# A change to a kernel

A Trainium2 kernel in raw Bass. Each change is traced through the code before it is run; then its result is given, and at the end why.

## The inputs

From the reference program:

~~~python
kernel_name = 'mk_xattn_ffn_d4_seqx_r8_81bec6'
~~~

The reference program's inputs, by name, type and shape:

~~~text
x: float32 [32, 128, 128]
ctx_1024: float32 [32, 128, 128]
fside_Bx16_0: float32 [32, 16]
mask_BxS2_if0: int32 [32, 128]
L0_xattn_w_q: float32 [128, 128]
L0_xattn_b_q: float32 [128]
L0_xattn_w_k: float32 [128, 128]
L0_xattn_b_k: float32 [128]
L0_xattn_w_v: float32 [128, 128]
L0_xattn_b_v: float32 [128]
L0_xattn_w_out: float32 [128, 128]
L0_xattn_b_out: float32 [128]
L0_ffn_w_freq_real: float32 [128, 128]
L0_ffn_w_freq_imag: float32 [128, 128]
L0_ffn_bias: float32 [128]
L1_xattn_Wk: float32 [128, 128]
L1_xattn_bk: float32 [128]
L1_xattn_Wv: float32 [128, 128]
L1_xattn_bv: float32 [128]
L1_xattn_Wq: float32 [128, 128]
L1_xattn_bq: float32 [128]
L1_xattn_Woff: float32 [80, 128]
L1_xattn_boff: float32 [80]
L1_xattn_Wo: float32 [128, 128]
L1_xattn_bo: float32 [128]
L1_ffn_gate_w: float32 [8, 128]
L1_ffn_w_up: float32 [8, 384, 128]
L1_ffn_w_down: float32 [8, 128, 192]
L1_ffn_sg_gate: float32 [192, 128]
L1_ffn_sg_up: float32 [192, 128]
L1_ffn_sg_down: float32 [128, 192]
L2_xattn_ln1_w: float32 [128]
L2_xattn_ln1_b: float32 [128]
L2_xattn_ln2_w: float32 [128]
L2_xattn_ln2_b: float32 [128]
L2_xattn_Wq: float32 [128, 1024]
L2_xattn_Wkv: float32 [128, 2048]
L2_xattn_Wout: float32 [1024, 128]
L2_ffn_router_w: float32 [128, 8]
L2_ffn_router_b: float32 [8]
L2_ffn_w1: float32 [8, 128, 1024]
L2_ffn_w2: float32 [8, 512, 128]
L3_xattn_Wq: float32 [128, 128]
L3_xattn_bq: float32 [128]
L3_xattn_Wk: float32 [128, 128]
L3_xattn_bk: float32 [128]
L3_ffn_gate_w: float32 [64, 128]
L3_ffn_gate_bias: float32 [64]
L3_ffn_Wg: float32 [64, 88, 128]
L3_ffn_Wu: float32 [64, 88, 128]
L3_ffn_Wd: float32 [64, 128, 88]
L3_ffn_Sg: float32 [176, 128]
L3_ffn_Su: float32 [176, 128]
L3_ffn_Sd: float32 [128, 176]
~~~

## The kernel

This version passes the check below. Parts that the changes do not touch are left out, as marked.

~~~python
from contextlib import ExitStack
import numpy as np
import concourse.bass as bass
from concourse import mybir
F32 = mybir.dt.float32
BF16 = mybir.dt.bfloat16
I32 = mybir.dt.int32
U16 = mybir.dt.uint16
U32 = mybir.dt.uint32
ALU = mybir.AluOpType
ACT = mybir.ActivationFunctionType
X = mybir.AxisListType.X
ds = bass.ds
P = 128
B = 32
GB = 4
G = B // GB
GT = GB * P
# ... lines 19 to 21 left out
H = 16
# ... lines 23 to 25 left out
    def __init__(self, sem, per, earlier=0):
        self.sem, self.per, self.credit = sem, per, per + 1 + earlier
    def at(self, g, n):
        return g * self.per + (self.credit + n)
# ... lines 30 to 47 left out
def more(g, b):
    return not isinstance(g, int) or g * GB + b < B
# ... lines 50 to 61 left out
    def take(self, n, dt=F32):
        words = n if dt == F32 else (n + 1) // 2
        assert self.used + words <= self.words, (self.used, words, self.words)
        at = self.words - self.used - words if self.from_end else self.used
        v = self.tensor[:, at:at + words]
        self.used += words
        return v if dt == F32 else v.bitcast(dt)
class Core:
    def __init__(self, nc, ctx, dram):
# ... lines 71 to 76 left out
        self.ln_rstd_done = self.counter("ln_rstd_done", 1)
        self.ln_xn_done = self.counter("ln_xn", GB)
        self.ln_turned = self.counter("ln_turned", 2)
        self.ln_copied = self.counter("ln_copied", 2)
# ... lines 81 to 84 left out
    def counter(self, name, per):
        s = Counter(self.sem(name), per)
        self.credits.append(s)
        return s
# ... lines 89 to 100 left out
def layernorm(core, src, start, dst_t, t_scale=None, t_bias=None, taken=False, twice=False, buffers=None):
# ... lines 102 to 163 left out
    def act(a):
        with a.Fori(0, G) as g:
            for half in range(2):
                a.wait_ge(turned.sem, turned.at(g, half + 1))
                out = dst_t[:, ds(g * GT + half * 2 * P, 2 * P)]
# ... lines 169 to 176 left out
def stage_attention0(core, arena, start):
# ... lines 178 to 184 left out
    kT = arena.take(GT)
    qm = [arena.take(GT) for _ in range(GB)]
# ... lines 187 to 191 left out
    nm2 = [arena.take(P, BF16) for _ in range(2)]
    nmT = [arena.take(P, BF16) for _ in range(2)]
    pT = [arena.take(GT) for _ in range(2 * QUADS)]
# ... lines 195 to 238 left out
    def dve(v):
# ... lines 240 to 254 left out
        def split_max(g, b, c):
# ... lines 256 to 258 left out
            parts = nm2[b % 2].rearrange("p (j s h) -> p j s h", s=2, h=H)
            every = n.unsqueeze(1).to_broadcast([P, 4, H])
            c.link(nc.vector.tensor_copy(parts[:, :, 0, :], every))
            nc.vector.tensor_tensor(parts[:, :, 1, :], every, parts[:, :, 0, :], ALU.subtract).then_inc(nms.sem, 1)
# ... lines 263 to 421 left out
def stage_fourier_ffn(core, arena, start):
# ... lines 423 to 428 left out
    xT = arena.take(GT)
# ... lines 430 to 432 left out
    ct = core.counter("f0_ct", 2)
    yd = core.counter("f0_yd", 2)
    xd = core.counter("f0_xd", 2)
    def load(s):
        s.dma_start(w, d["f0_w"]).then_inc(w_in, 16)
    def pool(p):
        fns["pool"](p)
        p.wait_ge(*ln_done)
        with p.Fori(0, G) as g:
            for half in range(2):
                p.wait_ge(yd.sem, yd.at(g, half - 1))
                nc.gpsimd.tensor_copy(xT[:, half * 2 * P:(half + 1) * 2 * P],
                                      xnT[:, ds(g * GT + half * 2 * P, 2 * P)]).then_inc(ct.sem, 1)
    def pe(t):
        fns["pe"](t)
        t.wait_ge(w_in, 16)
        nc.tensor.matmul(bank[4][:, 0:P], wr, cos, start=True, stop=False)
        nc.tensor.matmul(bank[4][:, 0:P], wi, sin, start=False, stop=True)
        nc.tensor.matmul(bank[4][:, P:2 * P], wi, cos, start=True, stop=False)
        nc.tensor.matmul(bank[4][:, P:2 * P], wr, msin, start=False, stop=True).then_inc(pre, 1)
        t.wait_ge(prec, 1)
        nc.tensor.matmul(bank[5][:, 0:P], ab[:, 0:P], cos, start=True, stop=False)
        nc.tensor.matmul(bank[5][:, 0:P], ab[:, P:2 * P], msin, start=False, stop=True).then_inc(pre, 1)
        t.wait_ge(prec, 2)
        with t.Fori(0, G) as g:
            for half in range(2):
                t.wait_ge(ct.sem, ct.at(g, half + 1))
                t.wait_ge(xd.sem, xd.at(g, half - 1))
                for b in range(2):
                    out = bank[2 + half][:, b * P:(b + 1) * P]
                    nc.tensor.matmul(out, xT[:, (half * 2 + b) * P:(half * 2 + b + 1) * P], m, start=True, stop=False)
                    ins = nc.tensor.matmul(out, core.ones_row, core.bias["ffn0"], start=False, stop=True)
                ins.then_inc(yd.sem, 1)
    def act(a):
        fns["act"](a)
        a.wait_ge(pre, 1)
        nc.scalar.activation(ab, bank[4][:, 0:2 * P], ACT.Copy).then_inc(prec, 1)
        a.wait_ge(pre, 2)
        nc.scalar.activation(m, bank[5][:, 0:P], ACT.Copy, scale=1.0 / P).then_inc(prec, 1)
    def dve(v):
        fns["dve"](v)
        with v.Fori(0, G) as g:
            for half in range(2):
                v.wait_ge(yd.sem, yd.at(g, half + 1))
                xs = x[:, ds(g * GT + half * 2 * P, 2 * P)]
                nc.vector.tensor_tensor(xs, xs, bank[2 + half][:, 0:2 * P], ALU.add).then_inc(xd.sem, 1)
                v.wait_ge(xd.sem, xd.at(g, half + 1))
                for b in (2 * half, 2 * half + 1):
                    take_stats(core, g * GB + b)
    return dict(load=load, pool=pool, dve=dve, pe=pe, act=act), [(xd.sem, xd.at(G, 0))]
def run_lagged(step, eng, chain=None, links=0):
    c = lambda g: (Chain(eng, chain, g, links),) if chain else ()
    with eng.Fori(0, G - 2) as g:
        cs = c(g)
        for b in range(2, GB + 2):
            step(g, b, *cs)
        assert not chain or cs[0].n == links + chain.per, (cs[0].n, links, chain.per)
    cs = c(G - 2)
    for b in range(2, 2 * GB + 2):
        step(G - 2, b, *cs)
def stage_attention1(core, arena, start):
    nc, d, bank = core.nc, core.dram, core.bank
    x, xnT, ctxT = core.x, core.xnT, core.ctxT
    NK, DH = 5, P // H
    R = H * NK
    OCTS = R // 8
    NO = GB * OCTS
    MOST = P - 16
    PIECE = H * P
    OWN = 4
    SCALE = 0.5 / DH ** 0.5
    w = arena.take(P + R + 2 * P + P)
    wq, woff, wkv, wo = w[:, 0:P], w[:, P:P + R], w[:, P + R:3 * P + R], w[:, 3 * P + R:4 * P + R]
    vecs = arena.take(2 + R)
    bq, token, ref = vecs[:, 0:1], vecs[:, 1:2], vecs[:, 2:2 + R]
    mask_i = arena.take(B)
    om, ones, slen, rslen = arena.take(B), arena.take(P), arena.take(B), arena.take(B)
    qpT, qn = arena.take(GT), arena.take(GT)
    cT = arena.take(GT)
    t_, n_, m_, ix, i0, dx = (arena.take(GB * R) for _ in range(6))
    w01 = arena.take(GB * R * 2)
# ... lines 514 to 520 stand in the diff
    mxs, sm = arena.take(H), arena.take(H)
    gv = [arena.take(2 * R * DH) for _ in range(2)]
    pv = arena.take(2 * R * DH)
    cxT = arena.take(P)
    places = nc.dram_tensor("a1_places", (GB, R, P), BF16, kind="Internal").ap()
    sampled = [bank[0], bank[1], bank[4], bank[5]]
    q_bank, rows_bank = bank[3], bank[2].bitcast(BF16)
    w_in, set_, pre = core.sem("a1_w_in"), core.sem("a1_set"), core.sem("a1_pre")
    lens = core.sem("a1_lens")
    fns, ln_done = layernorm(core, x, start, dst_t=xnT, taken=True)
    qpj = core.counter("a1_qpj", 1)
    qpc = core.counter("a1_qpc", 1)
    qtn = core.counter("a1_qtn", 2)
    qnc = core.counter("a1_qnc", 2)
    off = core.counter("a1_off", 1)
    offr = core.counter("a1_offr", 1)
    idx = core.counter("a1_idx", 1)
    rtt = core.counter("a1_rtt", GB)
    rtc = core.counter("a1_rtc", GB)
    ct = core.shared_counter("att_ct", GB, G)
    kvp = core.shared_counter("att_pj", GB, G)
    kvh = core.shared_counter("att_qd", GB, G)
    kvd = core.shared_counter("att_kvc", GB, G)
    kvl = core.counter("a1_kvl", 2 * GB)
    kvx = core.counter("a1_kvx", 32 * GB)
    kzero = core.sem("a1_kzero")
    stored = core.counter("a1_stored", 16 * GB)
    landed = [[core.counter(f"a1_landed{i}{k}", 16 * GB // 2) for k in range(NK)] for i in range(2)]
    hot = core.shared_counter("att_ex", GB * OWN, G)
    sq = core.counter("a1_sq", GB * 2 * (NK - OWN))
    hota = core.counter("a1_hota", GB * (NK - OWN))
    gat = core.shared_counter("att_av", NO, G)
    kp = core.shared_counter("att_nat", GB * NK, G)
    gc = core.shared_counter("att_mx", GB * NK, G)
    scd = core.shared_counter("att_nms", GB, G)
    exd = core.shared_counter("att_nmt", GB, G)
    pwd = core.shared_counter("att_qm_p", GB, G)
    awd = core.shared_counter("att_nmc", GB, G)
    vpd = core.shared_counter("att_aon", GB, G)
    cxt = core.shared_counter("att_aoc", GB, G)
    cxc = core.counter("a1_cxc", GB)
    yd = core.shared_counter("att_yd", GB, G)
# ... lines 563 to 569 stand in the diff
        s.dma_start(mask_i.bitcast(I32), d["a1_maskT"]).then_inc(w_in, 16)
    def pool(p):
        for sem, n in start:
            p.wait_ge(sem, n)
        nc.gpsimd.memset(ones, 1.0).then_inc(set_, 1)
        for t in kvs:
            nc.gpsimd.memset(t, 0.0).then_inc(kzero, 1)
        fns["pool"](p)
        def turn_in(g, b):
            p.wait_ge(kvp.sem, kvp.at(g, b - GB + 1))
            at = b % GB * P
            nc.gpsimd.tensor_copy(cT[:, at:at + P], ctxT[:, ds((g * GB + b) * P, P)]).then_inc(ct.sem, 1)
        def split_kv(g, b):
            k4 = parts(b)
            p.wait_ge(kvl.sem, kvl.at(g, 2 * b + 1))
            nc.gpsimd.tensor_tensor(k4[:, 2, 0], kvr, k4[:, 1, 0], ALU.subtract).then_inc(kvl.sem, 1)
        def sample_weights(g, b):
            p.wait_ge(pwd.sem, pwd.at(g, b + 1))
            at = b % GB * 2 * R
            nc.gpsimd.tensor_tensor(aw.rearrange("p (k i h) -> p k i h", i=2, h=H),
                                    w01[:, at:at + 2 * R].rearrange("p (k i h) -> p k i h", i=2, h=H),
                                    pw.rearrange("p (k h) -> p k h", h=H).unsqueeze(2).to_broadcast([P, NK, 2, H]),
                                    ALU.mult).then_inc(awd.sem, 1)
        def weigh_values(g, b):
            p.wait_ge(awd.sem, awd.at(g, b + 1))
            p.wait_ge(gc.sem, gc.at(g, (b + 1) * NK))
            p.wait_ge(cxt.sem, cxt.at(g, b))
            nc.gpsimd.tensor_tensor(pv.rearrange("p (r e) -> p r e", e=DH),
# ... lines 598 to 618 stand in the diff
            s.dma_start(parts(b)[MOST:P - 1, :, 1], parts(b)[MOST + 1:P, :, 0]).then_inc(kvx.sem, 16)
        def spread_places(g, b):
            s.wait_ge(rtc.sem, rtc.at(g, b + 1))
            s.dma_start(places[b % GB], rT[b % 2][0:R]).then_inc(stored.sem, 16)
            s.wait_ge(stored.sem, stored.at(g, 16 * (b + 1)))
            for k in range(NK):
                s.wait_ge(gat.sem, gat.at(g, (b - 2) * OCTS + 2 * (k + 1)))
                s.dma_start(hots[b % 2][:, k * PIECE:(k + 1) * PIECE],
# ... lines 627 to 638 stand in the diff
        for n in range(2, B):
            step(n // GB, n % GB)
    def pe(t):
        fns["pe"](t)
        t.wait_ge(w_in, 48)
        t.wait_ge(set_, 1)
        t.wait_ge(pre, 1)
        nc.tensor.matmul(bank[7][:, 0:B], ones, om, start=True, stop=True).then_inc(lens, 1)
        t.wait_ge(lens, 2)
        t.wait_ge(*ln_done)
        def project_q(g, b):
            t.wait_ge(qnc.sem, qnc.at(g, (b - 2) // 2 + 1))
            nc.tensor.matmul(q_bank, wq, xnT[:, ds((g * GB + b) * P, GT)], start=True, stop=True).then_inc(qpj.sem, 1)
        def offsets(g, b):
            t.wait_ge(qpc.sem, qpc.at(g, b // GB + 1))
            for i in range(GB):
                out = q_bank[:, i * R:(i + 1) * R]
                nc.tensor.matmul(out, qpT[:, i * P:(i + 1) * P], woff, start=True, stop=False)
                ins = nc.tensor.matmul(out, core.ones_row, core.bias["a1_off"], start=False, stop=True)
            ins.then_inc(off.sem, 1)
        def turn_q(g, b):
            t.wait_ge(qpc.sem, qpc.at(g, b // GB + 1))
            t.wait_ge(offr.sem, offr.at(g, b // GB + 1))
            for i in (b % GB, b % GB + 1):
                ins = nc.tensor.transpose(q_bank[:, i * P:(i + 1) * P], qpT[:, i * P:(i + 1) * P], core.ident)
            ins.then_inc(qtn.sem, 1)
        def project_kv(g, b):
            t.wait_ge(ct.sem, ct.at(g, b + 1))
            t.wait_ge(kvd.sem, kvd.at(g, b))
            out, at = bank[6][:, 0:2 * P], b % GB * P
            nc.tensor.matmul(out, cT[:, at:at + P], wkv, start=True, stop=False)
            nc.tensor.matmul(out, core.ones_row, core.bias["a1_kv"], start=False, stop=True).then_inc(kvp.sem, 1)
        def turn_rows(g, b):
            t.wait_ge(idx.sem, idx.at(g, b // GB + 1))
            t.wait_ge(rtc.sem, rtc.at(g, b))
            nc.tensor.transpose(rows_bank[0:R, b % 2 * P:(b % 2 + 1) * P], rows[:, b % GB * R:(b % GB + 1) * R],
                                core.ident_b).then_inc(rtt.sem, 1)
        def sample(g, n):
            b, m = divmod(n, OCTS)
            c = b * NK + m // 2
            if m == 0:
                t.wait_ge(kvx.sem, kvx.at(g, 32 * (b + 1)))
            if m % 2 == 0:
                t.wait_ge(gc.sem, gc.at(g, c - 3))
                k = m // 2
                if k < OWN:
# ... lines 685 to 691 stand in the diff
                for s in range(3):
                    ins = nc.tensor.matmul(sampled[c % 4][:, h * 4 * DH:(h + 1) * 4 * DH],
                                           hots[b % 2][:, at:at + P],
                                           k5[:, s, :, :, h * DH:(h + 1) * DH], start=s == 0, stop=s == 2)
            ins.then_inc(gat.sem, 1)
        def sum_ctx(g, b):
            t.wait_ge(vpd.sem, vpd.at(g, b + 1))
            t.wait_ge(cxc.sem, cxc.at(g, b))
            t.wait_ge(xd.sem, xd.at(g, b))
            for r in range(2 * NK):
                ins = nc.tensor.matmul(bank[7][:, 0:P], pv[:, r * P:(r + 1) * P], core.ident,
                                       start=r == 0, stop=r == 2 * NK - 1)
            ins.then_inc(cxt.sem, 1)
        def project_out(g, b):
            t.wait_ge(cxc.sem, cxc.at(g, b + 1))
            nc.tensor.matmul(bank[7][:, P:2 * P], cxT, wo, start=True, stop=False)
            nc.tensor.matmul(bank[7][:, P:2 * P], core.ones_row, core.bias["a1_out"], start=False, stop=True) \
                .then_inc(yd.sem, 1)
        def step(g, b):
            if not more(g, b):
                sum_ctx(g, b - 2)
                project_out(g, b - 2)
# ... lines 714 to 721 stand in the diff
                    project_out(g, b - 2)
                if m == 4 and b % 2 == 0 and more(g, b + 2):
                    turn_q(g, b + 2)
                if m == 5 and more(g, b + 2):
                    turn_rows(g, b + 2)
                if m == 6 and b % GB == 0 and more(g, b + 4):
                    project_q(g, b + 4)
                if m == 8 and b % GB == 0 and more(g, b + 4):
                    offsets(g, b + 4)
# ... lines 731 to 736 stand in the diff
        step(0, 0)
        step(0, 1)
        run_lagged(step, t)
# ... lines 740 to 746 stand in the diff
        def copy_qn(g, b):
            a.wait_ge(qtn.sem, qtn.at(g, b // 2 + 1))
            a.wait_ge(kp.sem, kp.at(g, (b - 2) * NK))
            at = slice(b % GB * P, (b % GB + 2) * P)
            nc.scalar.activation(qn[:, at], q_bank[:, at], ACT.Copy).then_inc(qnc.sem, 1)
        def copy_rows(g, b):
            a.wait_ge(rtt.sem, rtt.at(g, b + 1))
            a.wait_ge(stored.sem, stored.at(g, 16 * (b - 1)))
            nc.scalar.activation(rT[b % 2][0:R], rows_bank[0:R, b % 2 * P:(b % 2 + 1) * P], ACT.Copy) \
# ... lines 756 to 762 stand in the diff
            nc.scalar.activation(parts(b)[:, 1, 0], kvr, ACT.Copy).then_inc(kvl.sem, 1)
        def halves(b, k, half):
            at = k * PIECE + half * (PIECE // 2)
            return hots[b % 2][:, at:at + PIECE // 2]
        def squares(g, b, k, half):
            if half == 0:
                a.wait_ge(landed[b % 2][k].sem, landed[b % 2][k].at(g, 16 * (b // 2 + 1)))
            nc.scalar.activation(halves(b, k, half), halves(b, k, half), ACT.Square, bias=token, scale=-1.0) \
                .then_inc(sq.sem, 1)
        def hits(g, b, k, half):
            a.wait_ge(sq.sem, sq.at(g, 2 * (b * (NK - OWN) + k - OWN) + half + 1))
            ins = nc.scalar.activation(halves(b, k, half), halves(b, k, half), ACT.Relu, bias=ones[:, 0:1], scale=-1.0)
            if half == 1:
                ins.then_inc(hota.sem, 1)
        def copy_values(g, b, k):
            c = b * NK + k
            a.wait_ge(kp.sem, kp.at(g, c + 1))
            a.wait_ge(vpd.sem, vpd.at(g, b - 1))
            nc.scalar.activation(gv[b % 2][:, k * 2 * P:(k + 1) * 2 * P].rearrange("p (i h e) -> p i h e", i=2, h=H),
                                 sampled[c % 4].rearrange("p (h i v e) -> p i h v e", h=H, i=2, v=2)[:, :, :, 1, :],
                                 ACT.Copy).then_inc(gc.sem, 1)
        def exps(g, b):
            a.wait_ge(scd.sem, scd.at(g, b + 1))
            nc.scalar.activation(ee, sc, ACT.Exp, scale=SCALE).then_inc(exd.sem, 1)
        def copy_ctx(g, b):
            a.wait_ge(cxt.sem, cxt.at(g, b + 1))
            a.wait_ge(yd.sem, yd.at(g, b))
            nc.scalar.activation(cxT, bank[7][:, 0:P], ACT.Copy).then_inc(cxc.sem, 1)
        def step(g, b):
            if b and more(g, b - 1):
                copy_values(g, b - 1, NK - 1)
            if b >= 2:
                copy_ctx(g, b - 2)
            if b and more(g, b - 1):
# ... lines 797 to 810 stand in the diff
            if more(g, b + 2):
                copy_rows(g, b + 2)
            copy_values(g, b, 2)
            if more(g, b + 1):
                hits(g, b + 1, NK - 1, 0)
            if b % GB == 0 and more(g, b + 4):
                copy_q(g, b + 4)
            copy_values(g, b, 3)
            if more(g, b + 1):
                hits(g, b + 1, NK - 1, 1)
        a.wait_ge(set_, 1)
# ... lines 822 to 827 stand in the diff
        for half in range(2):
            squares(0, 0, NK - 1, half)
        for half in range(2):
            hits(0, 0, NK - 1, half)
        step(0, 0)
        step(0, 1)
        run_lagged(step, a)
    def dve(v):
        fns["dve"](v)
        v.wait_ge(w_in, 48)
        v.wait_ge(set_, 1)
        nc.vector.tensor_scalar(om, mask_i.bitcast(I32), -1.0, 1.0, ALU.mult, ALU.add).then_inc(pre, 1)
        v.wait_ge(lens, 1)
        nc.vector.tensor_scalar(slen, bank[7][:, 0:B], -1.0, None, ALU.add).then_inc(lens, 1)
        v.wait_ge(lens, 2)
        nc.vector.reciprocal(rslen, slen).then_inc(lens, 1)
        v.wait_ge(lens, 3)
        v3 = lambda a: a.rearrange("p (b r) -> p b r", b=GB)
        w4 = w01.rearrange("p (b i h) -> p b i h", i=2, h=H)
        by_head = lambda a: a.rearrange("p (b h) -> p b h", h=H)
        def spread(row, g, b):
            return row[:, ds(g * GB + b, GB)].unsqueeze(2).to_broadcast([P, GB, R])
        def wrap_turns(g, b, c):
            v.wait_ge(off.sem, off.at(g, b // GB + 1))
            nc.vector.tensor_tensor(v3(t_), v3(q_bank[:, 0:GB * R]),
                                    ref.unsqueeze(1).to_broadcast([P, GB, R]), ALU.add).then_inc(offr.sem, 1)
            v.wait_ge(offr.sem, offr.at(g, b // GB + 1))
            c.link(nc.vector.tensor_tensor(t_, t_, token.to_broadcast([P, GB * R]), ALU.add))
            c.link(nc.vector.tensor_tensor(v3(n_), v3(t_), spread(rslen, g, b), ALU.mult))
            c.link(nc.vector.tensor_scalar(n_, n_, -0.5, MAGIC, ALU.add, ALU.add))
        def wrap_rest(g, b, c):
            sl = spread(slen, g, b)
            c.link(nc.vector.scalar_tensor_tensor(v3(n_), v3(n_), MAGIC, sl, ALU.subtract, ALU.mult))
            c.link(nc.vector.tensor_tensor(t_, t_, n_, ALU.subtract))
            c.link(nc.vector.scalar_tensor_tensor(v3(m_), v3(t_), 0.0, sl, ALU.is_lt, ALU.mult))
            c.link(nc.vector.tensor_tensor(t_, t_, m_, ALU.add))
        def wrap_last(g, b, c):
            sl = spread(slen, g, b)
            c.link(nc.vector.tensor_tensor(v3(m_), v3(t_), sl, ALU.is_ge))
            c.link(nc.vector.tensor_tensor(v3(m_), v3(m_), sl, ALU.mult))
            c.link(nc.vector.tensor_tensor(t_, t_, m_, ALU.subtract))
        def cells(g, b, c):
            c.link(nc.vector.tensor_scalar(ix, t_, P / (P - 1.0), -0.5, ALU.mult, ALU.add))
            c.link(nc.vector.tensor_scalar(i0, ix, -0.5, MAGIC, ALU.add, ALU.add))
            c.link(nc.vector.tensor_scalar(i0, i0, MAGIC, None, ALU.subtract))
            c.link(nc.vector.tensor_tensor(dx, ix, i0, ALU.subtract))
        def place_rows(g, b):
            v.wait_ge(rtt.sem, rtt.at(g, b))
            nc.vector.tensor_scalar(rows, i0, 0.0, None, ALU.max).then_inc(idx.sem, 1)
        def cell_weights(g, b, c):
            v.wait_ge(awd.sem, awd.at(g, b))
            nc.vector.scalar_tensor_tensor(w4[:, :, 1], by_head(i0), 0.0, by_head(dx), ALU.is_ge, ALU.mult)
            c.link(nc.vector.tensor_scalar(t_, dx, -2.0, 1.0, ALU.mult, ALU.add))
            c.link(nc.vector.scalar_tensor_tensor(n_, i0, 0.0, t_, ALU.is_ge, ALU.mult))
            c.link(nc.vector.tensor_tensor(w4[:, :, 0], by_head(n_), by_head(dx), ALU.add))
        def rest_part(g, b):
            v.wait_ge(kvh.sem, kvh.at(g, b + 1))
            v.wait_ge(kvl.sem, kvl.at(g, 2 * b))
            nc.vector.tensor_tensor(kvr, bank[6][:, 0:2 * P], parts(b)[:, 0, 0], ALU.subtract).then_inc(kvd.sem, 1)
        def onehot(g, b, k):
            v.wait_ge(landed[b % 2][k].sem, landed[b % 2][k].at(g, 16 * (b // 2 + 1)))
            piece = hots[b % 2][:, k * PIECE:(k + 1) * PIECE]
            nc.vector.tensor_scalar(piece, piece, token, None, ALU.is_equal).then_inc(hot.sem, 1)
        def key_products(g, b, k):
            c = b * NK + k
            v.wait_ge(gat.sem, gat.at(g, b * OCTS + 2 * (k + 1)))
            if k == 0:
                v.wait_ge(qnc.sem, qnc.at(g, b // 2 + 1))
            g4 = sampled[c % 4].rearrange("p (h i v e) -> p i h v e", h=H, i=2, v=2)[:, :, :, 0, :]
            q4 = qn[:, b % GB * P:(b % GB + 1) * P].rearrange("p (h e) -> p h e", h=H)
            nc.vector.tensor_tensor(prod[:, k * 2 * P:(k + 1) * 2 * P].rearrange("p (i h e) -> p i h e", i=2, h=H), g4,
                                    q4.unsqueeze(1).to_broadcast([P, 2, H, DH]), ALU.mult).then_inc(kp.sem, 1)
        def scores(g, b, ch):
            at = b % GB * 2 * R
            v.wait_ge(kp.sem, kp.at(g, (b + 1) * NK))
            ch.link(nc.vector.tensor_reduce(s2, prod.rearrange("p (r e) -> p r e", e=DH), X, ALU.add))
            ch.link(nc.vector.tensor_tensor(s2, s2, w01[:, at:at + 2 * R], ALU.mult))
            s4 = s2.rearrange("p (k i h) -> p k i h", i=2, h=H)
            s3 = by_head(sc)
            ch.link(nc.vector.tensor_tensor(s3, s4[:, :, 0], s4[:, :, 1], ALU.add))
            ch.link(nc.vector.tensor_reduce(mxs, sc.rearrange("p (k h) -> p h k", h=H), X, ALU.max))
            nc.vector.tensor_tensor(s3, s3, mxs.unsqueeze(1).to_broadcast([P, NK, H]), ALU.subtract) \
                .then_inc(scd.sem, 1)
        def weights(g, b, ch):
            v.wait_ge(exd.sem, exd.at(g, b + 1))
            ch.link(nc.vector.tensor_reduce(sm, ee.rearrange("p (k h) -> p h k", h=H), X, ALU.add))
            ch.link(nc.vector.reciprocal(sm, sm))
            v.wait_ge(awd.sem, awd.at(g, b))
            nc.vector.scalar_tensor_tensor(by_head(pw), by_head(ee), 0.5, sm.unsqueeze(1).to_broadcast([P, NK, H]),
                                           ALU.mult, ALU.mult).then_inc(pwd.sem, 1)
        def update(g, b):
            v.wait_ge(yd.sem, yd.at(g, b + 1))
            xs = x[:, ds((g * GB + b) * P, P)]
            nc.vector.tensor_tensor(xs, xs, bank[7][:, P:2 * P], ALU.add).then_inc(xd.sem, 1)
        def step(g, b, c):
            if b and more(g, b - 1):
                key_products(g, b - 1, NK - 1)
                scores(g, b - 1, c)
            if not more(g, b):
                if more(g, b - 1):
                    weights(g, b - 1, c)
# ... lines 929 to 936 stand in the diff
            if b % GB == 2 and more(g, b + 2):
                place_rows(g, b + 2)
            if b >= 2:
                update(g, b - 2)
            for k in range(1, NK):
                if k < NK - 1:
                    key_products(g, b, k)
                if k < OWN and more(g, b + 1):
                    onehot(g, b + 1, k)
                if k == 1 and b % GB == 1 and more(g, b + 3):
                    wrap_rest(g, b + 3, c)
                if k == 2 and b % GB == 1 and more(g, b + 3):
                    wrap_last(g, b + 3, c)
                if k == 3 and b % GB == 1 and more(g, b + 3):
                    cells(g, b + 3, c)
            if b % GB == 0:
                cell_weights(g, b, c)
            if b % GB == 0 and more(g, b + 4):
                wrap_turns(g, b + 4, c)
# ... lines 956 to 961 stand in the diff
        place_rows(0, 0)
        for k in range(OWN):
            onehot(0, 0, k)
        step(0, 0, c)
        step(0, 1, c)
        run_lagged(step, v, chain, c.n)
    return dict(load=load, sp=sp, pool=pool, dve=dve, pe=pe, act=act), [(xd.sem, xd.at(G, 0))]
def stage_attention2(core, arena, start):
    nc, d, bank = core.nc, core.dram, core.bank
    x, xnT = core.x, core.xnT
    DH = 64
    TILES = H * DH // P
    SCALE = DH ** -0.5
    w = arena.take(4 * TILES * P)
    wq, wk, wv, wo = (w[:, i * TILES * P:(i + 1) * TILES * P] for i in range(4))
    lnp = arena.take(4)
    shift = arena.take(B * TILES)
    nat_buf, gain, cnT = arena.take(B * P), arena.take(B * TILES), arena.take(B * P)
    qT = arena.take(TILES * GT)
    kT = arena.take(TILES * GT)
    cT = arena.take(GT)
    v_rows = arena.take(GB * H * DH)
    nm, total, share = (arena.take(2 * H) for _ in range(3))
    probs = [arena.take(H * P) for _ in range(2)]
    pT = [[arena.take(GT) for _ in range(2)] for _ in range(2)]
    aoT = arena.take(H * DH)
    nat_bank, turned_bank, proj_bank = (bank[0], bank[6]), (bank[2], bank[3]), (bank[1], bank[5])
    Q0, K0, Q1, K1 = range(4)
    def columns(t, b):
        return slice(t * GT + b % GB * P, t * GT + (b % GB + 1) * P)
    def heads(b, half, part):
        at = b % 2 * H + half * 8 + part * 4
        return slice(at, at + 4)
    def probs_of(b, half, part):
        at = (half * 2 + part) * GT
        return probs[b % 2][:, at:at + GT]
    w_in, ctx_in, gain_set = (core.sem(f"a2_{n}") for n in ("w_in", "ctx_in", "gain_set"))
    ln_x, x_done = layernorm(core, x, start, dst_t=xnT, t_scale=lnp[:, 2:3], t_bias=lnp[:, 3:4], taken=True, twice=True)
    ln_ctx, ctx_done = layernorm(core, nat_buf, [(ctx_in, 16), (w_in, 48)] + start, dst_t=cnT,
                                 t_scale=lnp[:, 0:1], t_bias=lnp[:, 1:2],
                                 buffers=(qT[:, 0:6 * B], qT[:, 6 * B:10 * B], qT[:, 10 * B:11 * B]))
    pj = core.shared_counter("att_pj", 4 * GB, G)
    vp = core.shared_counter("att_proj", 2 * GB, G)
    qd = core.shared_counter("att_qd", 2 * GB, G)
    kc = core.shared_counter("att_kvc", 2 * GB, G)
    vc = core.shared_counter("att_qkv", 2 * GB, G)
    ct = core.shared_counter("att_ct", GB, G)
    nat = core.shared_counter("att_nat", 2 * GB, G)
    mx = core.shared_counter("att_mx", 2 * GB, G)
    ex = core.shared_counter("att_ex", 2 * GB, G)
    inv = core.shared_counter("att_nms", 2 * GB, G)
    norm = core.shared_counter("att_nmt", 2 * GB, G)
    tp = core.shared_counter("att_st", 4 * GB, G)
    pc = core.shared_counter("att_nmc", 4 * GB, G)
    av = core.shared_counter("att_av", 2 * GB, G)
    aon = core.shared_counter("att_aon", 2 * GB, G)
    yd = core.shared_counter("att_yd", GB, G)
    xd = core.shared_counter("att_xd", GB, G)
    def load(s):
        s.dma_start(w, d["a2_w"]).then_inc(w_in, 16)
        s.dma_start(lnp, d["a2_ln"]).then_inc(w_in, 16)
        s.dma_start(shift, d["a2_shift"]).then_inc(w_in, 16)
        s.dma_start(nat_buf, d["ctx"]).then_inc(ctx_in, 16)
    def pool(p):
        for f in (ln_x, ln_ctx):
            f["pool"](p)
        p.wait_ge(*ctx_done)
        def turn_in(g, b):
            p.wait_ge(vp.sem, vp.at(g, 2 * (b - GB + 1)))
            nc.gpsimd.tensor_copy(cT[:, b % GB * P:(b % GB + 1) * P], cnT[:, ds((g * GB + b) * P, P)]).then_inc(ct.sem, 1)
        def normalise(g, b, half):
            p.wait_ge(inv.sem, inv.at(g, 2 * b + half + 1))
            rows3 = probs[b % 2][:, half * 2 * GT:(half + 1) * 2 * GT].rearrange("p (h k) -> p h k", k=P)
            at = b % 2 * H + half * 8
            nc.gpsimd.tensor_tensor(rows3, rows3, share[:, at:at + 8].unsqueeze(2).to_broadcast([P, 8, P]),
                                    ALU.mult).then_inc(norm.sem, 1)
        def step(g, b):
            normalise(g, b, 1)
            if more(g, b + 2):
                turn_in(g, b + 2)
            if more(g, b + 1):
                normalise(g, b + 1, 0)
        turn_in(0, 0)
        turn_in(0, 1)
# ... lines 1046 to 1048 left out
    def dve(v):
# ... lines 1050 to 1059 left out
        def scale_q(g, b, half):
            v.wait_ge(pj.sem, pj.at(g, 4 * b + (Q1 if half else Q0) + 1))
            for i in range(4):
                t = half * 4 + i
                col = (g * GB + b) * TILES + t
                at = t * GT + b % GB * P
# ... lines 1066 to 1113 left out
    def pe(t):
# ... lines 1115 to 1152 left out
        def project_v(g, b, half, queries):
# ... lines 1154 to 1158 left out
            nc.tensor.matmul(proj_bank[half], cT[:, b % GB * P:(b % GB + 1) * P], wv[:, half * GT:(half + 1) * GT],
# ... lines 1160 to 1208 left out
    def act(a):
# ... lines 1210 to 1216 left out
        def copy_v(g, b, half):
            a.wait_ge(vp.sem, vp.at(g, 2 * b + half + 1))
            at = b % GB * H * DH + half * GT
            nc.scalar.activation(v_rows[:, at:at + GT], proj_bank[half], ACT.Copy).then_inc(vc.sem, 1)
# ... lines 1221 to 1231 left out
        def copy_out(g, b, half):
            a.wait_ge(av.sem, av.at(g, 2 * b + half + 1))
            a.wait_ge(yd.sem, yd.at(g, b))
            nc.scalar.activation(aoT[:, half * GT:(half + 1) * GT], bank[4], ACT.Copy).then_inc(aon.sem, 1)
# ... lines 1236 to 1262 left out
def attention3(core, arena, start):
# ... lines 1264 to 1268 left out
    qT, kT, pT = arena.take(GT), arena.take(GT), arena.take(GT)
# ... lines 1270 to 1290 left out
        for sem, n in start:
# ... lines 1292 to 1300 left out
    def pe_scores(t, g):
        t.wait_ge(pc.sem, pc.at(g, 0))
        nc.tensor.matmul(bank[0], w[:, 0:P], xnT[:, ds(g * GT, GT)], start=True, stop=True).then_inc(pj.sem, 1)
        nc.tensor.matmul(bank[1], w[:, P:2 * P], ctxT[:, ds(g * GT, GT)], start=True, stop=True) \
# ... lines 1305 to 1339 left out
    def act_values(a, g):
        a.wait_ge(nmt.sem, nmt.at(g, 1))
        nc.scalar.activation(nmT, bank[3].bitcast(BF16)[:, 0:GT], ACT.Copy).then_inc(nmc.sem, 1)
# ... lines 1343 to 1369 left out
class Router:
    def __init__(self, core, arena, tag, experts, links, steps, group):
        self.group = group
        self.core, self.e, self.steps = core, experts, steps
# ... lines 1374 to 1382 left out
        self.asked = core.counter(f"{tag}_asked", steps)
        self.answered = core.counter(f"{tag}_answered", steps)
        self.chain = core.counter(f"{tag}_chain", links)
# ... lines 1386 to 1505 left out
def stage_experts(tag, make_router, experts, top_k, shared, width, rows, quads, router_bias=None, before=None, group=GB):
# ... lines 1507 to 1521 left out
    def stage(core, arena, start):
# ... lines 1523 to 1541 left out
        scratch = arena.take(n_bufs * GT)
        bufs = [scratch[:, i * GT:(i + 1) * GT] for i in range(n_bufs)]
# ... lines 1544 to 1549 left out
        index = [arena.take(KH).bitcast(U32) for _ in range(2)]
        total, n_tiles, ends, starts, rest = (arena.take(experts) for _ in range(5))
# ... lines 1552 to 1556 left out
        y_index = [arena.take(4).bitcast(U32) for _ in range(quads)]
        y_weight = [arena.take(4) for _ in range(quads)]
# ... lines 1559 to 1614 left out
        slots = [xnT[:, i * GT:(i + 1) * GT] for i in range(8)]
# ... lines 1616 to 1728 left out
        def pe(t):
# ... lines 1730 to 1732 left out
            def shared_part(g, u):
                for k in range(2):
# ... lines 1735 to 1737 left out
                    nc.tensor.matmul(bank[u % 2 * 2 + k][0:rows, :], up[:, col:col + rows],
                                     xnT[:, ds(g * GT, GT)], start=True, stop=True).then_inc(ud.sem, 1)
# ... lines 1740 to 1868 left out
        def act(a):
# ... lines 1870 to 1917 left out
            def silu(g, u):
                a.wait_ge(gu.sem, gu.at(g, u + 1))
                a.wait_ge(hn.sem, hn.at(g, u - 1))
                gate, _, out = unit_views(u, sgs[u % 2])
# ... lines 1922 to 1953 left out
        def dve(v):
# ... lines 1955 to 1993 left out
            def add_shared(g, e):
                v.wait_ge(yd.sem, yd.at(g, e + 1))
                v.wait_ge(xd.sem, xd.at(g, e))
                xs_ = x[:, ds(g * GT, GT)]
# ... lines 1998 to 2099 left out
            def hidden(g, u):
# ... lines 2101 to 2103 left out
                _, upper, sg_ = unit_views(u, sgs[u % 2])
                _, _, out = unit_views(u, hs[u % 2])
# ... lines 2106 to 2118 left out
            with v.Fori(0, G // 2) as g:
                c = Chain(v, mixing, g)
                for i in range(4):
                    v.wait_ge(ga[i].sem, ga[i].at(g, 16))
                    xs_ = x[:, ds((4 * g + i) * (2 * P), 2 * P)].rearrange("p (s d) -> p s d", s=2)
                    parts = gathered[i].rearrange("p (s w) -> p s w", s=2)
# ... lines 2125 to 2127 left out
                    while width_ > P:
                        width_ //= 2
                        c.link(nc.vector.tensor_tensor(parts[:, :, 0:width_], parts[:, :, 0:width_],
                                                       parts[:, :, width_:2 * width_], ALU.add))
                    nc.vector.tensor_tensor(xs_, xs_, parts[:, :, 0:P], ALU.add).then_inc(mixed.sem, 1)
# ... lines 2133 to 2142 left out
def build(nc, d, out, last_stage):
    with ExitStack() as ctx:
        core = Core(nc, ctx, d)
        core.x = core.sb("x", B * P)
        core.ctxT = core.sb("ctxT", B * P)
        core.xnT = core.sb("xnT", B * P)
        core.ln_stat, core.ln_moments = core.sb("ln_stat", 6 * B)[:, :], core.sb("ln_moments", 4 * B)[:, :]
        core.ln_rstd, core.ln_xn = core.sb("ln_rstd", B)[:, :], core.sb("ln_xn", GT)
        consts = core.sb("consts", sum(CONSTS.values()))
        at = 0
# ... lines 2153 to 2155 left out
        core.held = core.sem("held")
        core.ident, core.ones_row = core.const["ident"], core.const["ones_row"]
        core.head_mask, core.neg_half = core.const["head_mask"], core.const["neg_half"]
        bias = core.sb("bias_rows", sum(BIAS_ROWS.values()))
        core.bias, at = {}, 0
# ... lines 2161 to 2164 left out
        core.bias_all, core.bf16_all = bias[:, :], cb[:, :]
        core.ident_b, core.sel_head = cb[:, 0:P], cb[:, P:P + H * P]
        core.earlier_b, core.ones_b = cb[:, P + H * P:2 * P + H * P], cb[:, 2 * P + H * P:3 * P + H * P]
# ... lines 2168 to 2178 left out
        def _(s):
# ... lines 2180 to 2196 left out
        def _(t):
# ... lines 2198 to 2200 left out
        def _(a):
# ... lines 2202 to 2204 left out
        def _(v):
# ... lines 2206 to 2208 left out
        def _(p):
# ... lines 2210 to 2233 left out
def lay_out(a):
    rows = np.zeros((P, sum(BIAS_ROWS.values())), np.float32)
    parts = {"a0_v": [a["L0_xattn_b_v"]], "a0_out": [a["L0_xattn_b_out"]], "ffn0": [a["L0_ffn_bias"]],
             "a1_kv": [a["L1_xattn_bk"], a["L1_xattn_bv"]], "a1_off": [a["L1_xattn_boff"].reshape(H, 5).T.reshape(-1)],
             "a1_out": [a["L1_xattn_bo"]], "router2": [a["L2_ffn_router_b"]]}
    rows[0] = np.concatenate([v for n in BIAS_ROWS for v in parts[n]])
# ... lines 2240 to 2307 left out
~~~

## The check

Each version is built for the chip and then run in the instruction-level simulator with its race detector on. The run must end, and the outputs must be finite and agree with the reference within bounds. A version can fail by a data race, a semaphore race, a deadlock, NaN or inf, wrong values, a read of memory that it has not written, or a refusal by the build. The simulator fills memory that was never written with NaN and refuses most reads of bytes that still belong to an earlier tile.

## Change 1, to the kernel above

~~~diff
--- before.py
+++ after.py
@@ -514,7 +514,7 @@
     rows = arena.take(GB * R, BF16)
     rT = [arena.take(P, BF16) for _ in range(2)]
     hots = [arena.take(R * P, BF16) for _ in range(2)]
-    kvs = [arena.take(3 * GT, BF16) for _ in range(2)]
+    kvs = [arena.take(3 * GT, BF16) for _ in range(GB)]
     kvr = arena.take(2 * P)
     prod = arena.take(2 * R * DH)
     s2, sc, ee, pw, aw = (arena.take(n) for n in (2 * R, R, R, R, 2 * R))
@@ -563,7 +563,7 @@
     xd = core.shared_counter("att_xd", GB, G)
     chain = core.shared_counter("att_chain", 17 + GB * (4 + 2), G)
     def parts(b):
-        return kvs[b % 2].rearrange("p (s i n) -> p s i n", s=3, i=2)
+        return kvs[b % GB].rearrange("p (s i n) -> p s i n", s=3, i=2)
     def load(s):
         s.dma_start(w, d["a1_w"]).then_inc(w_in, 16)
         s.dma_start(vecs, d["a1_vecs"]).then_inc(w_in, 16)
@@ -598,21 +598,23 @@
                                     gv[b % 2].rearrange("p (r e) -> p r e", e=DH),
                                     aw.unsqueeze(2).to_broadcast([P, 2 * R, DH]), ALU.mult).then_inc(vpd.sem, 1)
         def step(g, b):
+            if more(g, b + 3):
+                turn_in(g, b + 3)
             if more(g, b + 2):
-                turn_in(g, b + 2)
-            if more(g, b + 1):
-                split_kv(g, b + 1)
+                split_kv(g, b + 2)
             if b and more(g, b - 1):
                 sample_weights(g, b - 1)
                 weigh_values(g, b - 1)
         turn_in(0, 0)
         turn_in(0, 1)
+        turn_in(0, 2)
         split_kv(0, 0)
+        split_kv(0, 1)
         step(0, 0)
         step(0, 1)
         run_lagged(step, p)
     def sp(s):
-        s.wait_ge(kzero, 2)
+        s.wait_ge(kzero, GB)
         def shift_kv(g, b):
             s.wait_ge(kvl.sem, kvl.at(g, 2 * (b + 1)))
             s.dma_start(parts(b)[0:MOST, :, 1], parts(b)[1:MOST + 1, :, 0]).then_inc(kvx.sem, 16)
@@ -627,12 +629,12 @@
                             places[b % GB, k * H:(k + 1) * H, :].rearrange("r q -> (r q)").unsqueeze(0)
                             .to_broadcast([P, PIECE])).then_inc(landed[b % 2][k].sem, 16)
         def step(g, b):
-            if more(g, b + 1):
-                shift_kv(g, b + 1)
             if more(g, b + 2):
+                shift_kv(g, b + 2)
                 spread_places(g, b + 2)
         shift_kv(0, 0)
         spread_places(0, 0)
+        shift_kv(0, 1)
         spread_places(0, 1)
         step(0, 0)
         step(0, 1)
@@ -685,7 +687,7 @@
                     t.wait_ge(hot.sem, hot.at(g, b * OWN + k + 1))
                 else:
                     t.wait_ge(hota.sem, hota.at(g, b * (NK - OWN) + k - OWN + 1))
-            k5 = kvs[b % 2].rearrange("p (s i k e) -> p s i k e", s=3, i=2, k=2)
+            k5 = kvs[b % GB].rearrange("p (s i k e) -> p s i k e", s=3, i=2, k=2)
             for j in range(8):
                 h = m % 2 * 8 + j
                 at = (m * 8 + j) * P
@@ -714,8 +716,8 @@
                 return
             for m in range(OCTS):
                 sample(g, b * OCTS + m)
-                if m == 1 and more(g, b + 1):
-                    project_kv(g, b + 1)
+                if m == 1 and more(g, b + 2):
+                    project_kv(g, b + 2)
                 if m == 1 and b >= 2:
                     sum_ctx(g, b - 2)
                 if m == 3 and b >= 2:
@@ -731,6 +733,7 @@
         project_q(0, 0)
         offsets(0, 0)
         project_kv(0, 0)
+        project_kv(0, 1)
         turn_q(0, 0)
         turn_rows(0, 0)
         turn_rows(0, 1)
@@ -740,7 +743,7 @@
     def act(a):
         fns["act"](a)
         a.wait_ge(w_in, 48)
-        a.wait_ge(kzero, 2)
+        a.wait_ge(kzero, GB)
         def copy_q(g, b):
             a.wait_ge(qpj.sem, qpj.at(g, b // GB + 1))
             nc.scalar.activation(qpT, q_bank, ACT.Identity, bias=bq).then_inc(qpc.sem, 1)
@@ -756,7 +759,7 @@
                 .then_inc(rtc.sem, 1)
         def high_part(g, b):
             a.wait_ge(kvp.sem, kvp.at(g, b + 1))
-            a.wait_ge(gat.sem, gat.at(g, (b - 1) * OCTS))
+            a.wait_ge(gat.sem, gat.at(g, (b - 3) * OCTS))
             nc.scalar.activation(parts(b)[:, 0, 0], bank[6][:, 0:2 * P], ACT.Copy).then_inc(kvh.sem, 1)
         def middle_part(g, b):
             a.wait_ge(kvd.sem, kvd.at(g, b + 1))
@@ -797,14 +800,15 @@
                 exps(g, b - 1)
             if not more(g, b):
                 return
-            if more(g, b + 1):
-                high_part(g, b + 1)
+            if more(g, b + 2):
+                high_part(g, b + 2)
             copy_values(g, b, 0)
             if more(g, b + 1):
                 squares(g, b + 1, NK - 1, 0)
             copy_values(g, b, 1)
+            if more(g, b + 2):
+                middle_part(g, b + 2)
             if more(g, b + 1):
-                middle_part(g, b + 1)
                 squares(g, b + 1, NK - 1, 1)
             if b % 2 == 0 and more(g, b + 2):
                 copy_qn(g, b + 2)
@@ -822,6 +826,8 @@
         copy_q(0, 0)
         high_part(0, 0)
         middle_part(0, 0)
+        high_part(0, 1)
+        middle_part(0, 1)
         copy_qn(0, 0)
         copy_rows(0, 0)
         copy_rows(0, 1)
@@ -929,8 +935,9 @@
                 update(g, b - 2)
                 return
             key_products(g, b, 0)
+            if more(g, b + 2):
+                rest_part(g, b + 2)
             if more(g, b + 1):
-                rest_part(g, b + 1)
                 onehot(g, b + 1, 0)
             if b:
                 weights(g, b - 1, c)
@@ -956,6 +963,7 @@
         c = Chain(v, chain, 0)
         wrap_turns(0, 0, c)
         rest_part(0, 0)
+        rest_part(0, 1)
         wrap_rest(0, 0, c)
         wrap_last(0, 0, c)
         cells(0, 0, c)
~~~

### Trace

1. Hunks in order.
- `kvs`: two buffers become four (`range(GB)`), each 1536 bf16, or 3072 bytes per partition.
- `parts(b)`: index becomes `b % GB`.
- Pool `step`: `turn_in` leads by 3, `split_kv` by 2; the prologue gains `turn_in(0, 2)` and `split_kv(0, 1)`. Semaphores ct, kvp, kvl; buffers `cT`, `kvr`.
- `sp`: waits for `kzero` at GB; `shift_kv` leads by 2; the prologue gains `shift_kv(0, 1)`. Semaphores kvl, kvx.
- PE `sample`: `kvs[b % GB]`. PE `step`: `project_kv` leads by 2, with a prologue call for b=1. Bank 6; ct, kvd, kvp.
- ACT: waits for `kzero` at GB; `high_part` waits for gat at `(b - 3) * OCTS`; `high_part` and `middle_part` lead by 2, with prologue calls for b=1.
- DVE: `rest_part` leads by 2, with a prologue call for b=1.

2. Does the larger `kvs` fit? Growth is 2 × 3072 = 6144 bytes. Summing the printed takes with R=80, OCTS=10: this stage comes to 24,722 words after the change, while `stage_attention2` takes 32,868 words. The arena therefore already serves a larger stage. How two neighbouring stages share the ends of the arena, and when the next stage's `load` starts, is in lines left out, so no finding comes from there.

3. Zeroing. Pool runs `for t in kvs: nc.gpsimd.memset(t, 0.0).then_inc(kzero, 1)`, so `kzero` reaches 4. SP and ACT both wait for GB = 4, and DVE reaches `parts` only through `kvh`, which ACT increments after that wait. Every one of the four buffers is written before it is read, and the last partition of the shifted half keeps its zero.

4. Buffer reuse. `high_part(b)` writes slot b%4, last used by b-4. Its wait, `gat.at(g, (b - 3) * OCTS)`, stands for all ten samples of b-4. For b=4 that is 10 completed groups, exactly sample(0). For b=0 the value is credit - 30 = 41 - 30 = 11, already met. The shift DMAs of b-4 precede sample(b-4) if its kvx wait means what it says, which step 7 examines.

5. `cT`, bank 6 and `kvr`. `turn_in(3)` waits for kvp at 3-4+1 = 0 and writes slot 3; `turn_in(4)` waits for 1, so slot 0 was consumed. `project_kv(1)` waits for `kvd.at(g, 1)`: `rest_part(0)` has read bank 6, and that itself waited for `high_part(0)` through kvh. `rest_part(1)` waits for `kvl.at(g, 2)`, meaning `split_kv(0)` has finished with `kvr`. kvl is raised in turn by `middle_part` (2b+1) and `split_kv` (2b+2), and `middle_part(b+1)` follows kvd(b+2), hence `split_kv(b)`. The alternation is strict and each value has one meaning.

6. Can the longer lead deadlock? Prologue: PE does `project_kv(0)`, ACT `high_part(0)`, DVE `rest_part(0)`, ACT `middle_part(0)`, Pool `split_kv(0)`; then PE `project_kv(1)` (kvd 1), ACT `high_part(1)`, DVE `rest_part(1)` (kvl 2), `middle_part(1)`, `split_kv(1)`. PE then goes to `turn_q`, whose offr comes from `wrap_turns`, issued before `rest_part(0)` on DVE. No cycle.
Middle trip b=6: PE `project_kv(8)` after sample m=1 needs ct 9, from Pool step 5, and kvd 8, from `rest_part(7)` in DVE step 5. ACT `high_part(8)` needs kvp 9, which PE gives after two samples that depend only on earlier copies. Pool `split_kv(8)` needs `middle_part(8)`, after `copy_values(6, 1)`, whose vpd was given in Pool step 5. It advances.
End: n=29 handles 31 and n=30 handles none, by `more`. The largest dynamic index is n=25+3=28, under 32.

7. The kvx count. `shift_kv(b)` issues two DMAs, both `.then_inc(kvx.sem, 16)`; the one shown is `parts(b)[MOST:P - 1, :, 1]` together with `parts(b)[0:MOST, :, 1]`. PE waits at m=0 with `kvx.at(g, 32 * (b + 1))`. Is `shift_kv(b+1)` held back until all 32 increments of `shift_kv(b)` have arrived?
Before the change: `shift_kv(b+1)` waited for `split_kv(b+1)`, hence `middle_part(b+1)` and `rest_part(b+1)`. DVE issued `rest_part(b+1)` behind `key_products(b, 0)`, which waits for gat at b*10+2, so sample(b) had passed its kvx wait. Only one pair was ever in flight.

8. After the change, the prologue: SP runs `shift_kv(0, 0)`, `spread_places(0, 0)`, `shift_kv(0, 1)`. The second shift's only wait is `kvl.at(g, 4)`, which is `split_kv(0, 1)`. That chain is `middle_part(1)`, `rest_part(1)`, `high_part(1)`, `project_kv(1)`, as in step 5. No link waits for kvx. `spread_places(0, 0)` waits for `stored`, which its own DMA raises, and for gat at a count already in credit. So no wait for kvx orders the 32 increments of `shift_kv(0, 1)` after those of `shift_kv(0, 0)` when PE waits for 32 at sample(0, 0).

9. Does issue on one SP queue order them? The Trainium skill's DMA page says completion is not FIFO per issuing engine: a DMA runs on up to 16 engines that finish independently. It also says that when two DMAs in flight share one semaphore, a wait for the earlier one's count can be filled by the later one's early completions. The shapes sharpen it: `MOST` is 112 partitions, and the second piece covers 15, so on HWDGE an engine count below 16 makes SP post the remainder at once, without any data. To the check, early credit from `shift_kv(0, 1)` can complete the 32 in place of increments of `shift_kv(0, 0)`.

10. Steady state. `shift_kv(b+2)` is reached through `middle_part(b+2)`, behind `copy_values(b, 1)`: this proves sample(b) began, hence kvx 32*(b+1). It says nothing of `shift_kv(b+1)`, issued one SP step earlier. sample(b+1) waits for 32*(b+2), which a mix of b+1 and b+2 increments can satisfy. The ambiguity recurs on every trip.

11. Contrast with `landed`, also loaded for two b at once: it has one counter per `[b % 2][k]`, so no two in-flight DMAs share one. kvx stays a single counter, `core.counter("a1_kvx", 32 * GB)`, untouched by the diff.

12. Weighing. Buffer rotation, zeroing, bank 6 and the deadlock check close on printed lines; arena sharing remains unseen. The kvx fault is structural: a wait that increments of two different shifts can meet, from the first sample on. So the semaphore race ranks first. Forecast: the check fails with a semaphore race on a1_kvx.

Verdict before the run: it fails with a semaphore race (chance of passing: 8 in 100).

### Result

The version failed with a semaphore race.

~~~text
SemaphoreRace: SP (I-196) increments semaphore 152:a1_kvx from 161 to 177 and is not ordered after PE (I-3836)'s wait for it >= 161, which can be met by SP (I-181) (incremented it to 161) and also by this update: on hardware the wait may pass after either.
~~~

## Trying a fix

Steps 7, 8 and 10 found it. Credit 129 plus `shift_kv(0, 0)`'s 32 makes 161, raised by SP I-181 and awaited by PE I-3836; SP I-196 opens `shift_kv(0, 1)`, taking it to 177. A repair can order each pair after the previous pair's full count.

~~~diff
--- before.py
+++ after.py
@@ -618,4 +618,5 @@
         def shift_kv(g, b):
             s.wait_ge(kvl.sem, kvl.at(g, 2 * (b + 1)))
+            s.wait_ge(kvx.sem, kvx.at(g, 32 * b))
             s.dma_start(parts(b)[0:MOST, :, 1], parts(b)[1:MOST + 1, :, 0]).then_inc(kvx.sem, 16)
             s.dma_start(parts(b)[MOST:P - 1, :, 1], parts(b)[MOST + 1:P, :, 0]).then_inc(kvx.sem, 16)
~~~

Every increment of `shift_kv(b)` now follows all those counted at 32 * b, so no later pair can meet the PE's wait for an earlier one. For b=0 the credit meets the new wait; afterwards only DMAs already issued meet it, so no cycle is added. No buffer or semaphore is added, and the lead of two stays. The risk left is an arena or ordering fault in left-out lines that the first message hid. Chance of passing: 90 in 100.

The patched version passed the check.

The pass confirms that the new wait in `shift_kv` removes the reported race and adds no deadlock that the simulator finds; nothing was run on a chip. It cures the fault: the slots and the lead of two stay. SP now also waits for kvx before issuing what follows. One counter per `b % 2`, as `landed` has, would be another place to mend.

## Why change 1 failed

The rule is the check's: an increment that a wait did not count, but that can also meet it, must be ordered after the wait, or after the increments it counted. Before the change `key_products(b, 0)`, through its gat wait, gave the first order; the new wait gives the second. The Trainium skill's DMA page supports the rule: early completions can fill another DMA's count.

The trace in hindsight. The forecast before the run was right. Steps 7 to 9 decided it. Recounted: 24,722 and 32,868 words, 6144 bytes and index 28 hold; the second piece covers 15 partitions, the first 112. Step 4's "41 - 30 = 11" is wrong in its 41: the credit of the shared gat is set in left-out lines. Step 2's arena sharing also rests there. Step 6 is wrong that the two samples before `project_kv(8)` depend only on earlier copies: the first also waits for kvx, from the shift in SP step 4, and for hot, from `onehot` in DVE step 5. Both come from earlier steps, so its finding stands. Step 8 leaves out that `spread_places(0, 0)` also waits for rtc; that wait does not hang on kvx either. In the patched version PE's wait stands for the whole pair. That version's pass settles arena fit and deadlock for the simulator.

To carry over. When a change issues a DMA one iteration earlier, check whether the previous iteration's DMA on the same semaphore may still be in flight, and which wait proves that it has landed or that its consumer has already passed.
